# A change to a kernel

A Trainium2 kernel in Tile. Each change is traced through the code before it is run; then its result is given, and at the end why.

## The kernel

This version passes the check below. Parts that the changes do not touch are left out, as marked.

~~~python
import math
from contextlib import ExitStack
import concourse.bass as bass
import concourse.tile as tile
from concourse import mybir
from concourse.bass import ts
from concourse._compat import with_exitstack
F32 = mybir.dt.float32
AF = mybir.ActivationFunctionType
ALU = mybir.AluOpType
AX = mybir.AxisListType
PSUM = bass.MemoryType.PSUM
P = 128
C = 256
H = W = 64
N = H * W
HID = 64
NH, HD = 8, 32
CH = 512
NCH = N // CH
# ... lines 21 to 29 stand in the diff
KR, KC = BR + 4, BC + 4
KS = KC + 1
KP = KR * KS - 1
NV = 6
EPS_GN = 1e-5
EPS = 1e-6
KB = HD * 9
KW = 2 * KB + 2 * P
K_ID, K_G8, K_GM, K_CG, K_SG, K_SEL, K_END = 0, 128, 256, 260, 278, 296, 424
@with_exitstack
def conv_attention(ctx: ExitStack, tc: tile.TileContext, x, consts, kw, b1, w2, b2, b2r,
                   wkv, wq, brow, srow, wp, bp, dwb, band, out):
    nc = tc.nc
    B = x.shape[0]
# ... lines 44 to 50 stand in the diff
    op = pool("outs", 2)
    sp = pool("stats", 2)
    rotp = pool("rot", 1)
    wtp = pool("wt", 1)
    dcp = pool("scratch1", 1, space=bass.MemoryType.DRAM)
    ps = pool("ps", 5, space=PSUM)
    psk = pool("psk", 1, space=PSUM)
    pss = pool("pss", 1, space=PSUM)
    def const(name, shape, src=None):
        t = cp.tile(shape, F32, tag=name, name=name)
        if src is not None:
            nc.sync.dma_start(t, src)
        return t
    def bank(name):
        return ps.tile([P, CH], F32, tag="bank", name=name)
    def halves(a):
        return a.rearrange("(t p) n -> p t n", p=P)
# ... lines 68 to 87 stand in the diff
    gmask = ct[:, K_GM:K_GM + 4]
    cgrid = ct[:, K_CG:K_CG + 18]
    sgrid = ct[:, K_SG:K_SG + 18]
    sel = ct[:, K_SEL:K_SEL + P]
    b1_t = const("b1", [HID, 2], b1)
    w2_t = const("w2", [HID, 2 * C], w2)
    b2_t = const("b2", [P, 2], b2)
    b2r_t = const("b2r", [P, 2, HD], b2r)
    mhalf = const("mhalf", [P, 2])
    nc.gpsimd.memset(mhalf, -0.5)
    phalf = const("phalf", [P, 2])
# ... lines 99 to 105 stand in the diff
        nc.gpsimd.memset(v[:, :, HD, :], 1.0)
        vbuf.append(v)
    def gn_coefs(st, b, which):
# ... lines 109 to 149 stand in the diff
        pmod = pa[:, 2:].rearrange("p (t o) -> p t o", t=2)
        for t in range(2):
            for j in range(4):
# ... lines 153 to 159 stand in the diff
        nc.vector.tensor_add(mod, pmod, b2r_t)
# ... lines 161 to 183 stand in the diff
            hat = rotp.tile([P, 3, 18], F32, tag="hat", name=f"hat_{b}_{t}")
            nc.vector.tensor_scalar(hat[:, 0, :], u, -1.0, 0.0, ALU.mult, ALU.max)
# ... lines 186 to 192 stand in the diff
            nc.vector.tensor_mul(
                mix.rearrange("p n (y x) -> p n y x", y=3),
                hy.unsqueeze(3).to_broadcast([P, 9, 3, 3]),
                hx.unsqueeze(2).to_broadcast([P, 9, 3, 3]),
# ... lines 197 to 239 stand in the diff
                nc.sync.dma_start(d[:, :, W:CROWS], src[:, :, 0:hi])
            elif hi > N:
                nc.gpsimd.tensor_copy(d[:, :, CROWS - W:CROWS], mean)
# ... lines 243 to 254 stand in the diff
                r, dx = divmod(k, 3)
                to, of = max(0, 1 - dx), max(0, dx - 1)
                n = W - abs(dx - 1)
                for j in range(4):
                    for q in range(4):
                        nc.tensor.matmul(
                            pcs[q].rearrange("p (r w) -> p r w", w=W)[ts(j, HD), :, to:to + n],
                            lhsT=wt[ts(q, HD), j, k, :],
                            rhs=g[ts(q, HD), j, r:r + ROWS, of:of + n],
# ... lines 264 to 284 stand in the diff
    band_t = const("band", [KP, HD, BR * BC], band)
    eps_t = const("eps", [P, C])
    wscr = dcp.tile([P, 2, 3 * C], F32, tag="wraw", name="wraw")
    bscr = dcp.tile([1, 3 * C], F32, tag="braw", name="braw")
    wl = {}
    for name, src, bsrc in (("kv", wkv, brow[C:3 * C]), ("q", wq, brow[0:C])):
# ... lines 291 to 297 stand in the diff
        wsp.tile([P, C], F32, tag=k, name=f"soft{n}") for n, k in enumerate(("wkv", "wq", "bkv", "bq"))
    )
    sw = rp.tile([P, C], F32, tag="r1", name="soft4")
    nc.sync.dma_start(inv_t, srow.partition_broadcast(P))
    nc.scalar.activation(sa, inv_t, AF.Abs)
    nc.scalar.activation(se, sa, AF.Exp, scale=-1.0)
    nc.vector.tensor_scalar(su, se, 1.0, None, ALU.add)
    nc.scalar.activation(sa, su, AF.Ln)
    nc.vector.tensor_scalar(su, su, -1.0, None, ALU.add)
    nc.vector.tensor_scalar(sw, su, 1e-30, None, ALU.max)
    nc.vector.reciprocal(sw, sw)
    nc.vector.tensor_mul(sa, sa, sw)
    nc.vector.tensor_scalar(su, su, 0.0, None, ALU.is_equal)
    nc.vector.tensor_add(sa, sa, su)
    nc.vector.tensor_mul(sa, sa, se)
    nc.vector.tensor_scalar(inv_t, inv_t, 0.0, None, ALU.max)
    nc.vector.tensor_add(inv_t, inv_t, sa)
    nc.vector.reciprocal(inv_t, inv_t)
    nc.vector.tensor_scalar(eps_t, inv_t, EPS, None, ALU.mult)
    for (w, br), lo in zip(wl.values(), (0, 2 * C)):
        for t in range(2):
            nc.vector.tensor_mul(w[:, t, 0:C], w[:, t, 0:C], inv_t)
        nc.vector.tensor_mul(br[:, 0:C], br[:, 0:C], inv_t[0:1])
        n = w.shape[2]
        nc.sync.dma_start(wscr[:, :, lo:lo + n], w)
        nc.sync.dma_start(bscr[:, lo:lo + n], br)
    pb = pss.tile([P, 2], F32, tag="small", name="pb")
    for co in range(2):
        for t in range(2):
            nc.tensor.matmul(pb[:, co:co + 1], lhsT=wp_t[:, t, ts(co, P)], rhs=dwb_t[:, t:t + 1],
                             start=t == 0, stop=t == 1)
    nc.vector.tensor_add(bp_t, bp_t, pb)
    vpad = [dcp.tile([BC, H + 4, NJ, C], F32, tag=f"vpad{n}", name=f"vpad{n}") for n in range(2)]
    zt = xp.tile([BC * NJ, 2, C], F32, tag="x", name="zero")
    nc.gpsimd.memset(zt, 0.0)
    for v in vpad:
        for k in range(BC):
            for y in (0, H + 2):
# ... lines 336 to 399 stand in the diff
                nc.tensor.matmul(
                    pkv[hh],
                    lhsT=r[:, j, ts(hh, P)],
                    rhs=vbuf[n % NV][:, j, :, 4 * hh:4 * hh + 4],
                    start=T == 0, stop=T == NT - 1,
                )
        if n == NT // 2 - 1:
            kvx = sp.tile([P, 2, HD + 1, 4], F32, tag="kvx", name=f"kvx_{b}", bufs=1)
            for hh in range(2):
                nc.vector.tensor_mul(kvx[:, hh], pkv[hh], gmask.unsqueeze(1).to_broadcast([P, HD + 1, 4]))
            state[b]["kvx"] = kvx
    def load_blocks(b, n):
        quarter, c = divmod(n, KC)
        k, J = (c - 2) % BC, (c - 2) // BC
        lo, hi = max(0, -J), min(NJ, NJ - J)
        R = NR // 4 * quarter
        v = vpad[b % 2]
        at = ((k * (H + 4) + BR * R) * NJ + lo + J) * C
        nc.sync.dma_start(
            vh[c:KP:KS, ts(quarter % 2, NR // 4), lo:hi, :].rearrange("p R J n -> p R (J n)"),
            bass.AP(v.tensor, v.offset + at, [[NJ * C, KR], [BR * NJ * C, NR // 4], [1, (hi - lo) * C]]),
        )
    def depthwise(b, half, c):
        if c == 0:
            state[b]["fm"] = fmp.tile([P, 16, C], F32, tag="fm", name=f"fm_{b}_{half}")
        fm = state[b]["fm"]
        vb = vh.rearrange("p R (m j) (c h) -> p R m j c h", j=4, h=NH)
        pd = bank(f"pd_{b}_{half}_{c}").rearrange("p (k n) -> p k n", k=4)
        for k in range(4):
            for j in range(4):
                nc.tensor.matmul(
                    pd[ts(j, HD), k, :].rearrange("p (R m h) -> p R m h", R=4, m=4),
                    lhsT=band_t[:, c + k, :],
                    rhs=vb[:, :, :, j, c + k, :],
                    start=True, stop=True,
                    tile_position=(0, HD * j),
# ... lines 436 to 500 stand in the diff
                    py[:, co].rearrange("p y (J c) -> p J y c", c=BC),
                    lhsT=wp_t[:, t, ts(co, P)],
# ... lines 503 to 591 stand in the diff
    from concourse.bass_utils import run_bass_kernel_spmd
    a = {k.replace("L0_conv_", "").replace("L1_conv_", ""): np.asarray(v) for k, v in inputs.items()}
    x = a["x"]
    B = x.shape[0]
    p = np.arange(P)
    grid = np.arange(3, dtype=np.float32) - 1
    yy, xx = (v.ravel() for v in np.meshgrid(grid, grid, indexing="ij"))
    consts = np.concatenate(
        [
            np.eye(P),
            (p[:, None] // 8 == p[None, :] // 8) / 8.0,
            p[:, None] // HD == np.arange(4)[None, :],
            np.tile(np.concatenate([xx, yy]), (P, 1)),
            np.tile(np.concatenate([yy, -xx]), (P, 1)),
# ... lines 606 to 609 left out
    def by_channel(v):
        return v.reshape(NH, HD, *v.shape[1:]).swapaxes(0, 1).reshape(v.shape)
    def by_half(v):
        return v.reshape(2, P, -1).swapaxes(0, 1).reshape(P, -1)
    def column(v):
        return v.reshape(2, P).T
    wkv, bkv = a["Wkv"], a["bkv"]
    band = np.zeros((KR, KS, HD, BR, BC), np.float32)
    for r in range(BR):
        for c in range(BC):
            band[r:r + 5, c:c + 5, :, r, c] = a["dwc_w"][:, 0].transpose(1, 2, 0)
    arrays = {
        "x": x.reshape(B, C, N),
        "consts": consts,
        "kw": np.concatenate([by_half(a["base_kernel"].transpose(0, 2, 1, 3, 4).reshape(C, KB)),
                              by_half(np.concatenate([a["ap_w1"], a["meta_w1"]]).T)], axis=1),
        "b1": np.stack([a["ap_b1"], a["meta_b1"]], axis=1),
        "w2": np.concatenate([np.repeat(a["ap_w2"].T, HD, axis=1), a["meta_w2"].T], axis=1),
        "b2": column(np.repeat(a["ap_b2"], HD)),
        "b2r": np.repeat(a["meta_b2"].reshape(2, 4, 1, HD), HD, axis=2).reshape(2, P, HD).swapaxes(0, 1),
        "wkv": np.concatenate([wkv[:C], by_channel(wkv[C:])]).T,
        "wq": a["Wq"].T,
        "brow": np.concatenate([a["bq"], bkv[:C], by_channel(bkv[C:])]),
        "srow": a["scale_param"].reshape(C),
        "wp": by_channel(a["Wproj"].T),
        "bp": column(a["bproj"]),
        "dwb": column(np.repeat(a["dwc_b"], NH)),
        "band": band.reshape(KR * KS, HD, BR * BC)[:KP],
# ... lines 638 to 640 left out
    args = [
        nc.dram_tensor(k, v.shape, mybir.dt.from_np(v.dtype), kind="ExternalInput").ap()
        for k, v in arrays.items()
    ]
    out = nc.dram_tensor("out", (B, C, N), F32, kind="ExternalOutput").ap()
# ... lines 646 to 648 left out
    return r.results[0]["out"].reshape(x.shape)
~~~

## The check

Each version is built for the chip and then run in the instruction-level simulator with its race detector on. The run must end, and the outputs must be finite and agree with the reference within bounds. A version can fail by a data race, a semaphore race, a deadlock, NaN or inf, wrong values, a read of memory that it has not written, or a refusal by the build. The simulator fills memory that was never written with NaN and refuses most reads of bytes that still belong to an earlier tile. Tile gives a tile its slot at its first write; tiles of one tag take their slots in the order in which the code first writes them, while other ready work may be reordered; a deadlock over slots is found when the kernel is built. The race detector takes semaphore waits and drains, with what follows from them, as order. Queue order serves between TensorE's matmuls and transposes, except in the row-tile case below; on another engine it does not order a compute instruction's write after an earlier compute instruction's read, whatever the distance. It also counts as data races, when nothing orders them, two engines on one PSUM bank and 32-partition quadrant, reads included; two matmuls from different row tiles of one tiling mode into one bank and quadrant; and two Pool instructions in which different Q7 cores both read or both write the same 16 partitions, the cores being counted from each operand's start partition. A wait on an engine's compute instruction covers its earlier compute instructions. Most reads of SBUF or PSUM bytes last written under another tensor's name are refused, padding included.

## Change 1, to the kernel above

~~~diff
--- before.py
+++ after.py
@@ -21,9 +21,8 @@
 NT = N // P
 ROWS = CH // W
 LATE, LEAD = 3, 3
-UNITS = {4: 1, 8: 2, 12: 3}
-STATS = 9
-NXB = 2
+UNITS, SECOND = {3: 1, 7: 2, 11: 3}, 9
+STATS = {3: (0, 1), 5: (2,), 7: (3, 4), 9: (5, 6), 11: (7,)}
 CROWS = CH + 2 * W
 BR, BC = 8, 4
 NR, NJ = H // BR, W // BC
@@ -44,7 +43,7 @@
     def pool(name, bufs, **kw):
         return ctx.enter_context(tc.tile_pool(name=name, bufs=bufs, **kw))
     cp = pool("const", 1)
-    xp = pool("xin", 11)
+    xp = pool("xin", 12)
     fmp = pool("fm", 1)
     wsp = pool("ws", 1)
     rp = pool("rows", 2)
@@ -68,20 +67,25 @@
     state = {}
     def load_stats(b, i):
         if i == 0:
-            state[b] = {"x": {}, "st": sp.tile([P, 2, NCH, 6], F32, tag="st0", name=f"st0_{b}", bufs=1)}
+            state[b] = {"x": {}, "k": {}, "xs": {},
+                        "st": sp.tile([P, 2, NCH, 6], F32, tag="st0", name=f"st0_{b}", bufs=1)}
             if b > 1:
-                state[b]["xs"] = wsp.tile([P, 2, CH], F32, tag="wkv", name=f"xs_{b}")
+                state[b]["xw"] = wsp.tile([P, 2, CH], F32, tag="wkv", name=f"xs_{b}")
         if b > 1:
-            xt = state[b]["xs"]
+            xt = state[b]["xw"]
             for t in range(2):
                 nc.sync.dma_start(xt[:, t, :], x[b, ts(t, P), ts(i, CH)])
         else:
             xt = xp.tile([P, 2, CH], F32, tag="x", name=f"xs_{b}_{i}")
             nc.sync.dma_start(xt, halves(x[b])[:, :, ts(i, CH)])
+        state[b]["xs"][i] = xt
+    def take_stats(b, i):
+        xt = state[b]["xs"].pop(i)
         for t in range(2):
             nc.vector.bn_stats(state[b]["st"][:, t, i, :], xt[:, t, :])
     for i in range(NCH):
         load_stats(0, i)
+        take_stats(0, i)
     ct = const("consts", [P, K_END], consts)
     ident = ct[:, K_ID:K_ID + P]
     g8 = ct[:, K_G8:K_G8 + P]
@@ -99,7 +103,11 @@
     nc.gpsimd.memset(phalf, 0.5)
     pi2 = const("pi2", [P, 1])
     nc.gpsimd.memset(pi2, math.pi / 2)
-    xbuf = [const(f"xr{n}", [P, 4, CROWS]) for n in range(NXB)]
+    xbuf = [const("xr", [P, 4, CROWS])]
+    xbuf.append(fmp.tile([P, 16, C], F32, tag="fm", name="xr_first").rearrange("p T n -> p (T n)")
+                [:, 0:4 * CROWS].rearrange("p (g n) -> p g n", g=4))
+    def rows_of(b, u):
+        return xbuf[u % 2 if b == 0 else 0]
     vbuf = []
     for n in range(NV):
         v = const(f"v{n}", [P, 2, HD + 1, NH])
@@ -109,41 +117,46 @@
         mv = sp.tile([P, 2, 2], F32, tag="mv", name=f"mv{which}_{b}")
         for t in range(2):
             nc.vector.bn_aggr(mv[:, t, :], st[:, t])
+        yield
         mean, var = mv[:, :, 0], mv[:, :, 1]
         co = sp.tile([P, 5, 2], F32, tag=f"co{which}", name=f"co{which}_{b}")
         a, pooled, d, v, m = (co[:, k, :] for k in range(5))
         pm = pss.tile([P, 2], F32, tag="small", name=f"pm{which}_{b}")
         nc.tensor.matmul(pm, lhsT=g8, rhs=mean, start=True, stop=True)
-        yield
         nc.vector.tensor_copy(m, pm)
         nc.vector.tensor_sub(d, mean, m)
         nc.vector.tensor_mul(v, d, d)
         nc.vector.tensor_add(v, v, var)
+        yield
         pv = pss.tile([P, 2], F32, tag="small", name=f"pv{which}_{b}")
         nc.tensor.matmul(pv, lhsT=g8, rhs=v, start=True, stop=True)
-        yield
         vs = sp.tile([P, 2], F32, tag="vs", name=f"vs{which}_{b}")
         nc.vector.tensor_scalar(vs, pv, EPS_GN, None, ALU.add)
         nc.gpsimd.tensor_tensor(a, vs, mhalf, ALU.pow)
+        yield
         if which == 0:
             nc.vector.tensor_mul(pooled, d, a)
         return a, pooled, m
     def load_kernels(b):
         state[b]["kw"] = xp.tile([P, KW], F32, tag="x", name=f"kw_{b}")
         nc.sync.dma_start(state[b]["kw"], kw)
-    def modulate(b):
+    def prepare(b):
+        a, pooled, mean = yield from gn_coefs(state[b]["st"], b, 0)
         kw_t = state[b]["kw"]
         w1_t = kw_t[:, 2 * KB:KW].rearrange("p (t n) -> p t n", t=2)
-        a, pooled, mean = yield from gn_coefs(state[b]["st"], b, 0)
+        gm = rotp.tile([P, 2, 4], F32, tag="gm", name=f"gm_{b}")
+        for t in range(2):
+            nc.vector.tensor_scalar(gm[:, t, :], gmask, mean[:, t:t + 1], None, ALU.mult)
+        yield
         ph = pss.tile([HID, 2], F32, tag="small", name=f"ph_{b}")
         for k in range(2):
             for t in range(2):
                 nc.tensor.matmul(ph[:, k:k + 1], lhsT=w1_t[:, t, ts(k, HID)], rhs=pooled[:, t:t + 1],
                                  start=t == 0, stop=t == 1)
-        yield
         h = sp.tile([HID, 2], F32, tag="h", name=f"h_{b}")
         nc.vector.tensor_add(h, ph, b1_t)
         nc.vector.tensor_scalar(h, h, 0.0, None, ALU.max)
+        yield
         pa = pss.tile([P, 2 + 2 * HD], F32, tag="small", name=f"pa_{b}")
         for k in range(2):
             nc.tensor.matmul(pa[:, k:k + 1], lhsT=w2_t[:, ts(k, P)], rhs=h[:, 0:1], start=True, stop=True)
@@ -153,7 +166,6 @@
                 nc.tensor.matmul(pmod[ts(j, HD), t, :], lhsT=h[:, 1:2].to_broadcast([HID, HD]),
                                  rhs=w2_t[:, C + HD * (4 * t + j):C + HD * (4 * t + j + 1)], start=True, stop=True,
                                  tile_position=(0, HD * j))
-        yield
         z = sp.tile([P, 2], F32, tag="z", name=f"z_{b}")
         nc.vector.tensor_add(z, pa[:, 0:2], b2_t)
         mod = rotp.tile([P, 2, HD], F32, tag="mod", name=f"mod_{b}")
@@ -161,23 +173,21 @@
         nc.scalar.activation(mod, mod, AF.Tanh, scale=0.5)
         cs = sp.tile([P, 3, 2], F32, tag="cs", name=f"cs_{b}")
         nc.scalar.activation(cs[:, 2, :], z, AF.Tanh)
-        nc.vector.tensor_scalar(mod, mod, 0.5, 0.5, ALU.mult, ALU.add)
         nc.scalar.activation(cs[:, 0, :], cs[:, 2, :], AF.Sin, bias=pi2, scale=math.pi / 4)
         nc.scalar.activation(cs[:, 1, :], cs[:, 2, :], AF.Sin, scale=math.pi / 4)
-        state[b]["gn0"] = (a, mean, cs, mod, kw_t)
-    def rotate(b):
-        a, mean, cs, mod, kw_t = state[b]["gn0"]
-        wt = wtp.tile([P, 4, 9, HD], F32, tag="wt", name=f"wt_{b}")
+        yield
         edge = wtp.tile([P, NH], F32, tag="edge", name=f"edge_{b}")
-        shift = wtp.tile([P, 2, 4], F32, tag="shift", name=f"shift_{b}")
-        gm = rotp.tile([P, 2, 4], F32, tag="gm", name=f"gm_{b}")
-        for t in range(2):
-            nc.vector.tensor_scalar(gm[:, t, :], gmask, mean[:, t:t + 1], None, ALU.mult)
         pe = pss.tile([P, NH], F32, tag="small", name=f"pedge_{b}")
         nc.tensor.matmul(pe, lhsT=sel, rhs=gm.rearrange("p t j -> p (t j)"), start=True, stop=True)
         nc.vector.tensor_copy(edge, pe)
         state[b]["edge"] = edge
-        for t in range(2):
+        nc.vector.tensor_scalar(mod, mod, 0.5, 0.5, ALU.mult, ALU.add)
+        yield
+        wt = wtp.tile([P, 4, 9, HD], F32, tag="wt", name=f"wt_{b}")
+        shift = wtp.tile([P, 2, 4], F32, tag="shift", name=f"shift_{b}")
+        state[b]["wt"], state[b]["shift"] = wt, shift
+        mixes, bases, rots, sums = [], [], [], []
+        def weights(t):
             u = rotp.tile([P, 18], F32, tag="u", name=f"u_{b}_{t}")
             nc.vector.tensor_scalar(u, cgrid, cs[:, 0, t:t + 1], None, ALU.mult)
             nc.vector.scalar_tensor_tensor(u, sgrid, cs[:, 1, t:t + 1], u, ALU.mult, ALU.add)
@@ -186,7 +196,8 @@
             nc.vector.tensor_scalar(hat[:, 2, :], u, 0.0, None, ALU.max)
             nc.vector.tensor_add(u, hat[:, 0, :], hat[:, 2, :])
             nc.vector.tensor_scalar(hat[:, 1, :], u, -1.0, 1.0, ALU.mult, ALU.add)
-            mix = rotp.tile([P, 9, 9], F32, tag="mix", name=f"mix_{b}_{t}")
+            yield
+            mix = rotp.tile([P, 9, 9], F32, tag="mix", name=f"mix_{b}_{t}", bufs=2)
             hx = hat[:, :, 0:9].rearrange("p k n -> p n k")
             hy = hat[:, :, 9:18].rearrange("p k n -> p n k")
             nc.vector.tensor_scalar(hat[:, :, 9:18], hat[:, :, 9:18], a[:, t:t + 1], None, ALU.mult)
@@ -197,43 +208,66 @@
             )
             base = kw_t[:, ts(t, KB)].rearrange("p (o q) -> p o q", q=9)
             nc.gpsimd.tensor_mul(base, base, mod[:, t].unsqueeze(2).to_broadcast([P, HD, 9]))
-            rot = rotp.tile([P, 9, HD], F32, tag="rotw", name=f"rot_{b}_{t}", bufs=2)
-            for n in range(3):
-                tmp = xp.tile([P, 3, HD, 9], F32, tag="x", name=f"rtmp_{b}_{t}_{n}")
-                nc.gpsimd.tensor_mul(
-                    tmp,
-                    mix[:, 3 * n:3 * n + 3, :].unsqueeze(2).to_broadcast([P, 3, HD, 9]),
-                    base.unsqueeze(1).to_broadcast([P, 3, HD, 9]),
-                )
-                nc.vector.tensor_reduce(rot[:, 3 * n:3 * n + 3], tmp, AX.X, ALU.add)
-                if n < 2:
-                    yield
+            rots.append(rotp.tile([P, 9, HD], F32, tag="rotw", name=f"rot_{b}_{t}", bufs=2))
+            mixes.append(mix)
+            bases.append(base)
+        def products(t, n):
+            tmp = xp.tile([P, 3, HD, 9], F32, tag="x", name=f"rtmp_{b}_{t}_{n}")
+            nc.gpsimd.tensor_mul(
+                tmp,
+                mixes[t][:, 3 * n:3 * n + 3, :].unsqueeze(2).to_broadcast([P, 3, HD, 9]),
+                bases[t].unsqueeze(1).to_broadcast([P, 3, HD, 9]),
+            )
+            return tmp
+        def reduce(t, n, tmp):
+            nc.vector.tensor_reduce(rots[t][:, 3 * n:3 * n + 3], tmp, AX.X, ALU.add)
+        def finish(t):
             rs = rotp.tile([P, 3, HD], F32, tag="rsum", name=f"rsum_{b}_{t}")
-            nc.vector.tensor_reduce(rs, rot.rearrange("p (r x) o -> p x o r", x=3), AX.X, ALU.add)
-            nc.vector.tensor_add(rot[:, 4], rot[:, 4], sel[:, 0:HD])
-            for j in range(4):
+            nc.vector.tensor_reduce(rs, rots[t].rearrange("p (r x) o -> p x o r", x=3), AX.X, ALU.add)
+            sums.append(rs)
+            nc.vector.tensor_add(rots[t][:, 4], rots[t][:, 4], sel[:, 0:HD])
+        def spread(t, js):
+            for j in js:
                 for q in (t, 2 + t):
-                    nc.scalar.copy(wt[ts(q, HD), j], rot[ts(j, HD)])
-            yield
+                    nc.scalar.copy(wt[ts(q, HD), j], rots[t][ts(j, HD)])
+        def shifts(t):
             pb = pss.tile([P, 3], F32, tag="small", name=f"pbias_{b}_{t}")
             for j in range(4):
                 for dx in range(3):
-                    nc.tensor.matmul(pb[ts(j, HD), dx:dx + 1], lhsT=rs[:, dx, :], rhs=gm[:, t, j:j + 1],
+                    nc.tensor.matmul(pb[ts(j, HD), dx:dx + 1], lhsT=sums[t][:, dx, :], rhs=gm[:, t, j:j + 1],
                                      start=True, stop=True, tile_position=(0, HD * j))
             nc.vector.tensor_copy(shift[:, t, 0:3], pb)
             nc.vector.tensor_reduce(shift[:, t, 3:4], shift[:, t, 0:3], AX.X, ALU.add)
             nc.vector.tensor_scalar(shift[:, t, 3:4], shift[:, t, 3:4], -1.0, None, ALU.mult)
-        state[b]["wt"], state[b]["shift"] = wt, shift
-    def prepare(b):
-        yield from modulate(b)
+        yield from weights(0)
         yield
-        yield from rotate(b)
+        for t in range(2):
+            for n in range(3):
+                tmp = products(t, n)
+                if n == 0 and t == 1:
+                    spread(0, (2, 3))
+                    shifts(0)
+                yield
+                reduce(t, n, tmp)
+                if n == 0 and t == 0:
+                    yield from weights(1)
+                if n == 2:
+                    finish(t)
+                    yield
+                    spread(t, (0, 1))
+                    if t == 0:
+                        continue
+                    yield
+                    spread(1, (2, 3))
+                    shifts(1)
+                else:
+                    yield
     def load_rows(b, u):
         for q in range(4):
             i, t = 2 * u + q // 2, q % 2
             src = x[b, ts(t, P)].rearrange("(g c) n -> c g n", g=4)
             lo, hi = CH * i - W, CH * (i + 1) + W
-            d = xbuf[u % NXB][ts(q, HD)]
+            d = rows_of(b, u)[ts(q, HD)]
             mean = state[b]["edge"][ts(q, HD), ts(t, 4)].unsqueeze(2).to_broadcast([HD, 4, W])
             if lo < 0:
                 nc.gpsimd.tensor_copy(d[:, :, 0:W], mean)
@@ -243,12 +277,10 @@
                 nc.sync.dma_start(d[:, :, 0:CROWS - W], src[:, :, lo:N])
             else:
                 nc.sync.dma_start(d, src[:, :, lo:hi])
-    def conv0(b, u):
-        wt, shift = state[b]["wt"], state[b]["shift"]
-        if u == 0:
-            state[b]["st1"] = sp.tile([P, 2, NCH, 6], F32, tag="st1", name=f"st1_{b}")
-        g = xbuf[u % NXB].rearrange("p g (r w) -> p g r w", w=W)
-        pcs = [bank(f"pc_{b}_{u}_{q}") for q in range(4)]
+    def convolve(b, u):
+        wt = state[b]["wt"]
+        g = rows_of(b, u).rearrange("p g (r w) -> p g r w", w=W)
+        pcs = state[b]["pc"] = [bank(f"pc_{b}_{u}_{q}") for q in range(4)]
         order = (4, 3, 5, 1, 0, 2, 7, 6, 8)
         with tc.manual_schedule(engines={mybir.EngineType.PE}):
             for k in order:
@@ -264,21 +296,25 @@
                             start=k == order[0], stop=k == order[-1],
                             tile_position=(HD * q, HD * j),
                         )
-        for s in range(2):
-            i = 2 * u + s
-            xt = state[b]["x"][i] = xp.tile([P, 2, CH], F32, tag="x", name=f"x_{b}_{i}")
-            for t in range(2):
-                nc.scalar.activation(xt[:, t, :], pcs[2 * s + t], AF.Identity, bias=shift[:, t, 3:4])
-                e = xt[:, t, :].rearrange("p (r w) -> p r w", w=W)[:, :, 0:W:W - 1]
-                nc.vector.tensor_add(e, e, shift[:, t, 0:3:2].unsqueeze(1).to_broadcast([P, ROWS, 2]))
-                nc.vector.bn_stats(state[b]["st1"][:, t, i, :], xt[:, t, :])
+    def evict(b, u, q):
+        i, t = 2 * u + q // 2, q % 2
+        if t == 0:
+            state[b]["x"][i] = xp.tile([P, 2, CH], F32, tag="x", name=f"x_{b}_{i}")
+        nc.scalar.activation(state[b]["x"][i][:, t, :], state[b]["pc"][q], AF.Identity,
+                             bias=state[b]["shift"][:, t, 3:4])
+    def settle(b, u, q):
+        i, t = 2 * u + q // 2, q % 2
+        if u == 0 and q == 0:
+            state[b]["st1"] = sp.tile([P, 2, NCH, 6], F32, tag="st1", name=f"st1_{b}")
+        xt, shift = state[b]["x"][i], state[b]["shift"]
+        e = xt[:, t, :].rearrange("p (r w) -> p r w", w=W)[:, :, 0:W:W - 1]
+        nc.vector.tensor_add(e, e, shift[:, t, 0:3:2].unsqueeze(1).to_broadcast([P, ROWS, 2]))
+        nc.vector.bn_stats(state[b]["st1"][:, t, i, :], xt[:, t, :])
     load_kernels(0)
-    for _ in modulate(0):
+    for _ in prepare(0):
         pass
-    for _ in rotate(0):
-        pass
-    for n in range(NXB):
-        load_rows(0, n)
+    for u in range(2):
+        load_rows(0, u)
     wp_t = const("wp", [P, 2, C], halves(wp))
     bp_t = const("bp", [P, 2], bp)
     dwb_t = const("dwb", [P, 2], dwb)
@@ -291,7 +327,7 @@
         n = src.shape[1]
         w = xp.tile([P, 2, n], F32, tag="x", name=f"wl{name}")
         nc.sync.dma_start(w, halves(src))
-        br = rp.tile([1, n], F32, tag="r0", name=f"bl{name}", bufs=4)
+        br = rp.tile([1, n], F32, tag="r0", name=f"bl{name}", bufs=5)
         nc.sync.dma_start(br, bsrc.unsqueeze(0))
         wl[name] = (w, br)
     inv_t, sa, se, su = (
@@ -336,64 +372,84 @@
                 nc.sync.dma_start(v[k, y:y + 2].rearrange("y j n -> j y n"), zt[0:NJ])
     vh = const("vh", [KP, NR // 2, NJ, C])
     nc.gpsimd.memset(vh, 0.0)
-    def fold(b, name):
+    def fold_load(b, name):
         lo, n = (0, 2 * C) if name == "kv" else (2 * C, C)
-        a, m = state[b]["gn1"]
         w = wsp.tile([P, 2, n], F32, tag=f"w{name}", name=f"w{name}_{b}")
         nc.sync.dma_start(w, wscr[:, :, lo:lo + n])
         br = wsp.tile([P, n], F32, tag=f"b{name}", name=f"b{name}_{b}")
         nc.sync.dma_start(br, bscr[0, lo:lo + n].partition_broadcast(P))
-        for t in range(2):
-            nc.vector.tensor_scalar(w[:, t, :], w[:, t, :], a[:, t:t + 1], None, ALU.mult)
+        state[b][name] = (w, br)
+    def fold_scale(b, name):
+        w, _ = state[b][name]
+        for t in range(2):
+            nc.vector.tensor_scalar(w[:, t, :], w[:, t, :], state[b]["gn1"][0][:, t:t + 1], None, ALU.mult)
+    def fold_shift(b, name):
+        w, br = state[b][name]
+        n = br.shape[1]
         pb = bank(f"pb{name}_{b}")
         for t in range(2):
-            nc.tensor.matmul(pb[:, 0:n], lhsT=m[:, t:t + 1].to_broadcast([P, P]), rhs=w[:, t, :], start=t == 0, stop=t == 1)
+            nc.tensor.matmul(pb[:, 0:n], lhsT=state[b]["gn1"][1][:, t:t + 1].to_broadcast([P, P]), rhs=w[:, t, :],
+                             start=t == 0, stop=t == 1)
         nc.vector.tensor_sub(br, br, pb[:, 0:n])
-        state[b][name] = (w, br)
     def norm1(b):
         a, _, m = yield from gn_coefs(state[b]["st1"], b, 1)
         state[b]["gn1"] = (a, m)
-        fold(b, "kv")
+        fold_scale(b, "kv")
         yield
-    def focus(r, name, eng, inverse):
-        s = sp.tile([P, 4, 2], F32, tag="s", name=f"s_{name}", bufs=5)
-        s2, s6, f = s[:, 0, :], s[:, 1, :], s[:, 2, :]
-        nc.vector.scalar_tensor_tensor(r, r, 0.0, eps_t.unsqueeze(1).to_broadcast([P, 2, C]), ALU.max, ALU.add)
-        r2 = rp.tile([P, 2, C], F32, tag="r1", name=f"r2_{name}")
+        fold_shift(b, "kv")
+    def focus(r, name):
+        return {"r": r, "name": name, "s": sp.tile([P, 4, 2], F32, tag="s", name=f"s_{name}", bufs=5)}
+    def relu(f):
+        nc.vector.scalar_tensor_tensor(f["r"], f["r"], 0.0, eps_t.unsqueeze(1).to_broadcast([P, 2, C]),
+                                       ALU.max, ALU.add)
+    def squares(f, k):
+        if k == 0:
+            f["r2"] = rp.tile([P, 2, C], F32, tag="r1", name=f"r2_{f['name']}")
         for j in range(2):
-            nc.scalar.activation(r2[:, j, :], r[:, j, :], AF.Square, accum_out=s2[:, j:j + 1])
-        eng.tensor_mul(r, r2, r)
+            nc.scalar.activation(f["r2"][:, j, :], f["r"][:, j, :], AF.Square, accum_out=f["s"][:, k, j:j + 1])
+    def cube(f):
+        nc.gpsimd.tensor_mul(f["r"], f["r2"], f["r"])
+    def ratio(f, inverse):
+        s2, s6, q = (f["s"][:, k, :] for k in range(3))
+        over, under = (s6, s2) if inverse else (s2, s6)
+        nc.vector.reciprocal(q, under)
+        nc.vector.tensor_mul(q, q, over)
+    def root(f):
+        nc.gpsimd.tensor_tensor(f["s"][:, 3, :], f["s"][:, 2, :], phalf, ALU.pow)
+    def key_products(b, n, j):
+        w, _ = state[b]["kv"]
+        if j == 0:
+            r = rp.tile([P, 2, C], F32, tag="r0", name=f"rk_{b}_{n}", bufs=5)
+            state[b]["k"][n] = focus(r, f"k_{b}_{n}")
+            state[b]["k"][n]["pm"] = []
+        T = 2 * n + j
+        pm = bank(f"pk_{b}_{T}")
+        for t in range(2):
+            nc.tensor.matmul(pm, lhsT=state[b]["x"][n // 2][:, t, T % BC:CH:BC], rhs=w[:, t, :],
+                             start=t == 0, stop=t == 1)
+        state[b]["k"][n]["pm"].append(pm)
+    def key_bias(b, n, j):
+        _, br = state[b]["kv"]
+        f = state[b]["k"][n]
+        pm = f["pm"][j]
+        nc.vector.tensor_add(f["r"][:, j, :], pm[:, 0:C], br[:, 0:C])
+        if j == 1:
+            relu(f)
+        nc.vector.tensor_add(vbuf[n % NV][:, j, 0:HD, :].rearrange("p c h -> p (c h)"), pm[:, C:2 * C], br[:, C:2 * C])
+    def key_store(b, n):
         for j in range(2):
-            nc.scalar.activation(r2[:, j, :], r[:, j, :], AF.Square, accum_out=s6[:, j:j + 1])
-        over, under = (s6, s2) if inverse else (s2, s6)
-        nc.vector.reciprocal(f, under)
-        nc.vector.tensor_mul(f, f, over)
-        nc.gpsimd.tensor_tensor(s[:, 3, :], f, phalf, ALU.pow)
-        return s[:, 3, :]
-    def keys(b, n):
-        w, br = state[b]["kv"]
-        xt = state[b]["x"][n // 2]
-        v = vbuf[n % NV]
-        r = rp.tile([P, 2, C], F32, tag="r0", name=f"rk_{b}_{n}", bufs=4)
+            k, y = (2 * n + j) % BC, ROWS * (n // 2) + 2
+            nc.sync.dma_start(vpad[b % 2][k, y:y + ROWS].rearrange("y j n -> (y j) n"),
+                              vbuf[n % NV][:, j, 0:HD, :].rearrange("p c h -> p (c h)"))
+    def key_scale(b, n):
+        f = state[b]["k"][n]
         for j in range(2):
-            T = 2 * n + j
-            pm = bank(f"pk_{b}_{T}")
-            for t in range(2):
-                nc.tensor.matmul(pm, lhsT=xt[:, t, T % BC:CH:BC], rhs=w[:, t, :], start=t == 0, stop=t == 1)
-            nc.vector.tensor_add(r[:, j, :], pm[:, 0:C], br[:, 0:C])
-            nc.vector.tensor_add(v[:, j, 0:HD, :].rearrange("p c h -> p (c h)"), pm[:, C:2 * C], br[:, C:2 * C])
-            k, y = T % BC, ROWS * (n // 2) + 2
-            nc.sync.dma_start(vpad[b % 2][k, y:y + ROWS].rearrange("y j n -> (y j) n"),
-                              v[:, j, 0:HD, :].rearrange("p c h -> p (c h)"))
-        f = focus(r, f"k_{b}_{n}", nc.gpsimd, False)
-        for j in range(2):
-            nc.scalar.mul(r[:, j, :], r[:, j, :], f[:, j:j + 1])
-        state[b].setdefault("k", {})[n] = r
+            nc.scalar.mul(f["r"][:, j, :], f["r"][:, j, :], f["s"][:, 3, j:j + 1])
     def values(b, n):
         if n == 0:
             state[b]["pkv"] = [psk.tile([P, HD + 1, 4], F32, tag=f"kv{hh}", name=f"pkv{hh}_{b}") for hh in range(2)]
         pkv = state[b]["pkv"]
-        r = state[b]["k"].pop(n)
+        r = state[b]["k"].pop(n)["r"]
         for j in range(2):
             T = 2 * n + j
             for hh in range(2):
@@ -436,65 +492,69 @@
                 )
         nc.scalar.copy(fm[:, :, c * NH:(c + 4) * NH].rearrange("p T (k h) -> p k T h", k=4),
                        pd.rearrange("p k (T h) -> p k T h", h=NH))
-    def blocked(b, i, R):
-        xq = op.tile([P, 2, 2 * P], F32, tag="xq", name=f"xq_{b}_{i}_{R}", bufs=1)
+    def blocked(b, m):
+        i, R = divmod(m, 2)
+        xq = op.tile([P, 2, 2 * P], F32, tag="xq", name=f"xq_{b}_{m}")
         xt = state[b]["x"][i].rearrange("p t (y R J c) -> p t R J y c", y=BR, R=2, c=BC)
         for t in range(2):
             nc.scalar.copy(xq[:, t, :].rearrange("p (J y c) -> p J y c", y=BR, c=BC), xt[:, t, R])
-        return xq
-    def queries(b, i, R):
-        xq = blocked(b, i, R)
-        w, br = state[b]["q"]
-        name = f"{b}_{i}_{R}"
-        pq = bank(f"pq_{name}").rearrange("p (j n) -> p j n", j=2)
+        state[b]["xq"][m] = xq
+    def query_products(b, m):
+        xq, (w, _) = state[b]["xq"].pop(m), state[b]["q"]
+        pq = bank(f"pq_{b}_{m}").rearrange("p (j n) -> p j n", j=2)
         for j in range(2):
             for t in range(2):
                 nc.tensor.matmul(pq[:, j, :], lhsT=xq[:, t, ts(j, P)], rhs=w[:, t, :],
                                  start=t == 0, stop=t == 1)
-        r = rp.tile([P, 2, C], F32, tag="r0", name=f"rq_{name}", bufs=4)
-        nc.vector.tensor_add(r, pq, br.unsqueeze(1).to_broadcast([P, 2, C]))
-        return r, focus(r, f"q_{name}", nc.vector, True)
-    def turn(b, i, R, r3):
-        pt = bank(f"pt_{b}_{i}_{R}").rearrange("p (t j n) -> p t j n", t=2, j=2)
+        f = focus(rp.tile([P, 2, C], F32, tag="r0", name=f"rq_{b}_{m}", bufs=5), f"q_{b}_{m}")
+        f["pq"] = pq
+        state[b]["f"][m] = f
+    def query_bias(b, m):
+        f = state[b]["f"][m]
+        nc.vector.tensor_add(f["r"], f["pq"], state[b]["q"][1].unsqueeze(1).to_broadcast([P, 2, C]))
+        relu(f)
+    def turn(b, m):
+        pt = bank(f"pt_{b}_{m}").rearrange("p (t j n) -> p t j n", t=2, j=2)
         for j in range(2):
             for t in range(2):
-                nc.tensor.transpose(pt[:, t, j, :], r3[:, j, ts(t, P)], ident)
-        qT = op.tile([P, 2, 2, P], F32, tag="qT", name=f"qT_{b}_{i}_{R}", bufs=1)
-        nc.scalar.copy(qT, pt)
-        return qT
-    def attend(b, i, R, f, qT):
-        name = f"{b}_{i}_{R}"
-        kvx, fm = state[b]["kvx"], state[b]["fm"]
-        z = op.tile([P, 2, NH], F32, tag="zz", name=f"zz_{name}")
+                nc.tensor.transpose(pt[:, t, j, :], state[b]["f"][m]["r"][:, j, ts(t, P)], ident)
+        state[b]["pt"] = pt
+    def turned(b, m):
+        qT = op.tile([P, 2, 2, P], F32, tag="qT", name=f"qT_{b}_{m}", bufs=1)
+        nc.scalar.copy(qT, state[b]["pt"])
+        state[b]["qT"] = qT
+    def attend(b, m):
+        kvx, fm, qT = state[b]["kvx"], state[b]["fm"], state[b]["qT"]
+        factor = state[b]["f"].pop(m)["s"][:, 3, :]
+        z = op.tile([P, 2, NH], F32, tag="zz", name=f"zz_{b}_{m}")
         pns = []
         for j in range(2):
-            pn = psk.tile([P, HD + 1, NH], F32, tag=f"kv{j}", name=f"pn_{name}_{j}")
+            pn = psk.tile([P, HD + 1, NH], F32, tag=f"kv{j}", name=f"pn_{b}_{m}_{j}")
             for hh in range(2):
                 nc.tensor.matmul(pn[:, :, 4 * hh:4 * hh + 4], lhsT=qT[:, hh, j, :], rhs=kvx[:, hh],
                                  start=True, stop=True)
-            nc.vector.scalar_tensor_tensor(z[:, j, :], f[:, j:j + 1].to_broadcast([P, NH]), EPS, pn[:, HD, :],
+            nc.vector.scalar_tensor_tensor(z[:, j, :], factor[:, j:j + 1].to_broadcast([P, NH]), EPS, pn[:, HD, :],
                                            ALU.mult, ALU.add)
             pns.append(pn)
         nc.vector.reciprocal(z, z)
-        os = []
+        state[b]["o"] = []
         for j in range(2):
-            o = op.tile([P, HD, NH], F32, tag="o", name=f"o_{name}_{j}")
+            o = op.tile([P, HD, NH], F32, tag="o", name=f"o_{b}_{m}_{j}")
             nc.vector.tensor_mul(o, pns[j][:, 0:HD, :], z[:, j, :].unsqueeze(1).to_broadcast([P, HD, NH]))
             o = o.rearrange("p c h -> p (c h)")
-            nc.gpsimd.tensor_add(o, o, fm[:, 4 * (i % 4) + 2 * R + j, :])
-            os.append(o)
-        return os
-    def turn_back(b, i, R, os):
-        po = bank(f"po_{b}_{i}_{R}").rearrange("p (t j n) -> p t j n", t=2, j=2)
+            nc.gpsimd.tensor_add(o, o, fm[:, 2 * (m % NCH) + j, :])
+            state[b]["o"].append(o)
+    def turn_back(b, m):
+        po = bank(f"po_{b}_{m}").rearrange("p (t j n) -> p t j n", t=2, j=2)
         for j in range(2):
             for t in range(2):
-                nc.tensor.transpose(po[:, t, j, :], os[j][:, ts(t, P)], ident)
-        oT = op.tile([P, 2, 2 * P], F32, tag="oT", name=f"oT_{b}_{i}_{R}", bufs=1)
+                nc.tensor.transpose(po[:, t, j, :], state[b]["o"][j][:, ts(t, P)], ident)
+        oT = op.tile([P, 2, 2 * P], F32, tag="oT", name=f"oT_{b}_{m}", bufs=1)
         nc.scalar.copy(oT.rearrange("p t (j n) -> p t j n", j=2), po)
-        return oT
-    def project(b, i, R, oT):
-        xt = state[b]["x"][i].rearrange("p t (y R n) -> p t R y n", y=BR, R=2)
-        py = bank(f"py_{b}_{i}_{R}").rearrange("p (t y n) -> p t y n", t=2, y=BR)
+        state[b]["oT"] = oT
+    def project(b, m):
+        oT = state[b]["oT"]
+        py = bank(f"py_{b}_{m}").rearrange("p (t y n) -> p t y n", t=2, y=BR)
         for co in range(2):
             for t in range(2):
                 nc.tensor.matmul(
@@ -503,89 +563,224 @@
                     rhs=oT[:, t, :].rearrange("p (J y c) -> p J y c", y=BR, c=BC),
                     start=t == 0, stop=t == 1,
                 )
+        state[b]["py"] = py
+    def add_up(b, m):
+        i, R = divmod(m, 2)
+        xt = state[b]["x"][i].rearrange("p t (y R n) -> p t R y n", y=BR, R=2)
         for co in range(2):
-            nc.vector.scalar_tensor_tensor(xt[:, co, R], py[:, co], bp_t[:, co:co + 1], xt[:, co, R],
+            nc.vector.scalar_tensor_tensor(xt[:, co, R], state[b]["py"][:, co], bp_t[:, co:co + 1], xt[:, co, R],
                                            ALU.add, ALU.add)
+    def store(b, m):
+        i, R = divmod(m, 2)
         if R == 1:
             nc.sync.dma_start(halves(out[b])[:, :, ts(i, CH)], state[b]["x"].pop(i))
-    def attention(b, q, each):
-        o = {}
-        n = 2 * NCH
-        for p in range(n + 2):
-            if p - 1 in q:
-                qT = turn(b, (p - 1) // 2, (p - 1) % 2, q[p - 1][0])
-            if p + 1 < n:
-                q[p + 1] = queries(b, (p + 1) // 2, (p + 1) % 2)
-            each(p, 0)
-            if p - 2 in o:
-                oT = turn_back(b, (p - 2) // 2, p % 2, o.pop(p - 2))
-            if p - 1 in q:
-                o[p - 1] = attend(b, (p - 1) // 2, (p - 1) % 2, q.pop(p - 1)[1], qT)
-            if p >= 2:
-                project(b, (p - 2) // 2, p % 2, oT)
-            each(p, 1)
-    def convolve(b, u):
-        conv0(b, u)
-        if u + NXB < NCH // 2:
-            load_rows(b, u + NXB)
+    def more_stats(b, i):
+        take_stats(b, i)
+        if i + 1 < NCH:
+            load_stats(b, i + 1)
     for u in range(NCH // 2):
         convolve(0, u)
+        for q in range(4):
+            evict(0, u, q)
+            settle(0, u, q)
+        if u < 2:
+            load_rows(0, u + 2)
+    fold_load(0, "kv")
     for _ in norm1(0):
         pass
-    for b in range(B):
+    NP = NT // 2
+    def key_step(b, n, made):
+        k = state[b]["k"]
+        key_products(b, n, 0)
+        if n >= 2:
+            ratio(k[n - 2], False)
+            root(k[n - 2])
+        if n >= 1:
+            squares(k[n - 1], 0)
+            cube(k[n - 1])
+        if n >= 2:
+            key_scale(b, n - 2)
+        key_bias(b, n, 0)
+        next(made, None)
+        key_products(b, n, 1)
+        if n >= 1:
+            squares(k[n - 1], 1)
+        key_bias(b, n, 1)
+        if n >= LATE:
+            values(b, n - LATE)
+        next(made, None)
+    def between(b, more):
+        k, f = state[b]["k"], state[b]["f"]
+        query_products(b, 0)
+        if more:
+            convolve(b + 1, 0)
+        ratio(k[NP - 2], False)
+        root(k[NP - 2])
+        squares(k[NP - 1], 0)
+        cube(k[NP - 1])
+        key_scale(b, NP - 2)
+        query_bias(b, 0)
+        blocked(b, 2)
+        squares(k[NP - 1], 1)
+        ratio(k[NP - 1], False)
+        root(k[NP - 1])
+        key_scale(b, NP - 1)
+        squares(f[0], 0)
+        cube(f[0])
+        query_products(b, 1)
+        query_bias(b, 1)
+        for n in range(NP - LATE, NP):
+            values(b, n)
+        if more:
+            for q in range(4):
+                evict(b + 1, 0, q)
+        squares(f[0], 1)
+        squares(f[1], 0)
+        if more:
+            load_rows(b + 1, 1)
+            if b + 2 < B:
+                load_stats(b + 2, 0)
+        for c in range(0, HD, 4):
+            depthwise(b, 0, c)
+        if more:
+            for q in range(4):
+                settle(b + 1, 0, q)
+    def attention_step(b, p, chain):
         more = b + 1 < B
-        first = 0 if b == 0 else LEAD
-        start = 4 if b == 0 else LEAD
-        for n in range(first, NT // 2):
-            if n == first:
-                fold(b, "q")
-            keys(b, n)
-            if n >= LATE:
-                values(b, n - LATE)
-            if more and b == 0 and n < start:
-                for i in (2 * n, 2 * n + 1):
-                    load_stats(1, i)
-            if 6 <= n < 14:
-                load_blocks(b, 2 * n - 12)
-                load_blocks(b, 2 * n - 11)
-            if more and n >= start:
-                if n == start:
-                    load_kernels(b + 1)
-                    made = prepare(b + 1)
-                next(made, None)
-                if n in (12, 13):
-                    load_rows(b + 1, n - 12)
-        if more:
+        f = state[b]["f"]
+        n = p - NP + 1 if more else -1
+        u = UNITS.get(p - 1) if more else None
+        if p - 1 < NP:
+            ratio(f[p - 1], True)
+            root(f[p - 1])
+        if u:
+            evict(b + 1, u, 0)
+        if p >= 3:
+            add_up(b, p - 3)
+        if p - 1 < NP:
+            turn(b, p - 1)
+            turned(b, p - 1)
+        if u:
+            evict(b + 1, u, 1)
+            settle(b + 1, u, 0)
+            settle(b + 1, u, 1)
+        if p < NP:
+            cube(f[p])
+        if p + 1 < NP:
+            query_products(b, p + 1)
+            query_bias(b, p + 1)
+        if chain and p < NP - 1:
+            next(chain, None)
+        if n >= 0:
+            k = state[b + 1]["k"]
+            key_products(b + 1, n, 0)
+            key_products(b + 1, n, 1)
+            if n == 2:
+                ratio(k[0], False)
+                root(k[0])
+            if n >= 1:
+                squares(k[n - 1], 0)
+                cube(k[n - 1])
+            key_bias(b + 1, n, 0)
+            key_bias(b + 1, n, 1)
+        if u:
+            evict(b + 1, u, 2)
+        if p == SECOND:
+            for c in range(0, HD, 4):
+                depthwise(b, 1, c)
+            if b + 2 < B:
+                for i in STATS[p]:
+                    more_stats(b + 2, i)
+        if p >= 2:
+            turn_back(b, p - 2)
+        if u:
+            evict(b + 1, u, 3)
+        if p + 2 < NP:
+            blocked(b, p + 2)
+        if p < NP:
+            squares(f[p], 1)
+        if p + 1 < NP:
+            squares(f[p + 1], 0)
+        if n == 2:
+            key_scale(b + 1, 0)
+        if n >= 1:
+            squares(k[n - 1], 1)
+        if p - 1 < NP:
+            attend(b, p - 1)
+        if p >= 2:
+            project(b, p - 2)
+        if u:
+            settle(b + 1, u, 2)
+            settle(b + 1, u, 3)
+        if chain:
+            next(chain, None)
+        if p <= NCH:
+            load_blocks(b, 2 * p + 14)
+            load_blocks(b, 2 * p + 15)
+        if p >= 3:
+            store(b, p - 3)
+        if n >= 1:
+            key_store(b + 1, n - 1)
+        if more and p in UNITS:
+            u = UNITS[p]
+            convolve(b + 1, u)
+            if u < 3:
+                load_rows(b + 1, u + 1)
+        if b + 2 < B and p in STATS and p != SECOND:
+            for i in STATS[p]:
+                more_stats(b + 2, i)
+    with tc.manual_schedule():
+        fold_load(0, "q")
+        made = iter(())
+        for b in range(B):
+            more = b + 1 < B
+            state[b]["f"], state[b]["xq"] = {}, {}
+            for n in range(0 if b == 0 else LEAD, NP):
+                if b == 0 and n < 4:
+                    load_stats(1, 2 * n)
+                    load_stats(1, 2 * n + 1)
+                if b == 0 and n == 4:
+                    load_kernels(1)
+                    made = prepare(1)
+                key_step(b, n, made)
+                if b == 0 and n < 4:
+                    take_stats(1, 2 * n)
+                    take_stats(1, 2 * n + 1)
+                if n >= 1:
+                    key_store(b, n - 1)
+                if b > 0 and n == LEAD:
+                    fold_load(b, "q")
+                if n == 5:
+                    fold_scale(b, "q")
+                if n == 6:
+                    fold_shift(b, "q")
+                if 7 <= n < 15:
+                    load_blocks(b, 2 * n - 14)
+                    load_blocks(b, 2 * n - 13)
+                if more and n == 11:
+                    load_rows(b + 1, 0)
+                if n >= NP - 2:
+                    blocked(b, n - NP + 2)
+            key_store(b, NP - 1)
             for _ in made:
                 pass
-            convolve(b + 1, 0)
-        q = {0: queries(b, 0, 0)}
-        for c in range(0, HD, 4):
-            depthwise(b, 0, c)
-            if c % 8 == 4 and c // 8 < LATE:
-                values(b, NT // 2 - LATE + c // 8)
-        def each(p, late):
-            if late and p < 8:
-                load_blocks(b, 2 * p + 16)
-                load_blocks(b, 2 * p + 17)
-            if not late and p == 9:
-                for c in range(0, HD, 4):
-                    depthwise(b, 1, c)
-            if not more:
-                return
-            if p in (13, 14):
-                if p == 13 and not late:
-                    state[b]["next"] = norm1(b + 1)
-                next(state[b]["next"], None)
-            if not late:
-                if STATS <= p < STATS + NCH and b + 2 < B:
-                    load_stats(b + 2, p - STATS)
-                if p > 2 * NCH - 2:
-                    keys(b + 1, p - 2 * NCH + 1)
-            elif p in UNITS:
-                convolve(b + 1, UNITS[p])
-        attention(b, q, each)
-        del state[b]
+            between(b, more)
+            chain = None
+            for p in range(1, NP + 2):
+                if more and p == 12:
+                    fold_load(b + 1, "kv")
+                if more and p == 13:
+                    chain = norm1(b + 1)
+                    next(chain)
+                if b + 2 < B and p == NP - 1:
+                    made = prepare(b + 2)
+                    load_kernels(b + 2)
+                attention_step(b, p, chain if p >= 13 else None)
+                if p >= NP - 1:
+                    next(made, None)
+            add_up(b, NP - 1)
+            store(b, NP - 1)
+            del state[b]
 def kernel(**inputs):
     import numpy as np
     import concourse.bacc as bacc
~~~

### Trace

1. Hunks in order.
- Constants: `UNITS` shifts, `SECOND` is added, `STATS` becomes a map; `NXB` goes.
- Pool `xin`: 11 to 12 slots.
- `load_stats` loses its `bn_stats`, which moves to `take_stats`; `xw` sits in tag `wkv`.
- `xbuf[1]` becomes a view of tile `xr_first` in tag `fm`.
- `gn_coefs` yields move. `modulate` and `rotate` merge into `prepare`; `mix` gets 2 slots.
- `conv0` splits into `convolve`, `evict`, `settle`.
- `r0`: 4 to 5 slots; `xq`: 1 to 2.
- `fold`, `focus`, `keys`, `queries`, `attention` split into stages.
- The main loop runs under `tc.manual_schedule()`, so slots and order follow the code.

2. Space. `xr1` gave [4, 640] fp32 = 10240 bytes per partition. Growth: one `x` slot 4096, one `r0` slot 2048, one `xq` slot 2048, one `mix` slot 324 (352 padded): 8544 in all. `xr_first` has the shape of `fm`, and 4·640 = 2560 of its 4096 elements are used. Space shrinks. PSUM stays 5 + 2 + 1 banks.

3. Does any read of `xbuf[1]` outlive its slot? `rows_of` returns `xbuf[u % 2 if b == 0 else 0]`, so only (0,1) and (0,3) use it. `load_rows(0, 3)` follows `convolve(0, 1)`, and `convolve(0, 3)` ends in the setup loop. The next `fm` tile is written by `depthwise(0, 0, 0)` in `between(0)`. Later images have one buffer: `load_rows(b + 1, 0)` at n = 11, convolve in `between`, then `load_rows(b + 1, 1)`, convolve at p = 3, and so on. Each load follows its reader.

4. Is `edge` set before `load_rows(b + 1, 0)`? Yields in `prepare`: three in `gn_coefs`, one after `gm`, one after `h`, one after the Sin calls, then `edge` is set and the seventh comes. For b = 0 two calls per n from n = 4 give 16 by n = 11. For later b, three calls at p = 15..17 precede 18 more. The whole generator needs 24 resumptions; `for _ in made` finishes it before `between` reads `wt` and `shift`. Spreads cover j 0..3 and q (0,2), (1,3), hence all of `wt`.

5. Tag `small`, one slot: can two tiles overlap in code order? `pm`, `pv`, `ph`, `pa`, `pe` and `pbias` are each written and read before the next yield. `norm1` resumes at p = 13 (three times) and p = 14 (twice), ending with `fold_shift`; `prepare(b + 2)` first resumes at p = 15. No overlap, and `kv` is ready before `key_products` at p = 15.

6. Banks, five slots. `between`: `pq0` plus four `pc` fill five; the last pk tiles were read by `key_bias(15)`. `query_products(b, 1)` comes after `query_bias(b, 0)`. The pd tiles follow the evicts and `query_bias(b, 1)`. End of step 3: `py` plus four `pc`, again five. Step 4: `evict(…, 0)` and `add_up` precede `turn`; `turned` and `evict(…, 1)` precede the query; `turn_back` comes after `evict(…, 2)`. At p = 17 the two pk tiles are read before po is written. Every slot needed has its reader earlier in the code, so no cycle arises here.

7. Tag `x`, twelve slots. b = 0, n = 0..3: eight x tiles plus two to four `xs`, at most 12. Then `kw` and one rtmp: ten. `evict(1, 0, …)`: ten. Step 4: `evict` makes x_2 and x_3 while the eight tiles of b live, as `store(b, 1)` is later: 8 + 4 = 12. Step 8: six plus six. Step 12: four plus eight. At p = 15 `load_kernels(b + 2)`: two (after stores at 12 and 14) plus eight plus one = 11. It fits exactly at the peaks.

8. Do `r0`, `r1`, `s` and `wkv` fit? `query_bias(b, 1)` writes its tile while keys 13, 14, 15 and rq_0 live: five of five. In the loop there are four. `r1`: `squares(f[p], 1)` is issued before `squares(f[p + 1], 0)`, so two suffice. `s`: k14, k15, f0, f1 in `between`, four of five. `wkv`: xw is written after `key_products(b, 15, 1)`, and its last `take_stats` is at p = 11, while `fold_load(b + 1, "kv")` comes at p = 12. The lists 0,1 / 2 / 3,4 / 5,6 / 7 take each chunk once, with the next load after it. All fit.

9. Does the pipeline keep the arithmetic? key_step n: `ratio(k[n - 2])`, `squares(k[n - 1], 0)`, `cube`, `key_scale(n - 2)`, `squares(k[n - 1], 1)`, `values(n - 3)`. `between` scales 14 and 15 before `values` 13..15. Across images, p = 15..17 make keys 0..2 and scale 0; n = 3 takes the ratio of k[1] and the squares of k[2]. Queries: f[p] is cubed in step p, then squared, its ratio is taken in p + 1, then `attend`. `turn(p - 1)` reads the cubed r. `attend` uses `2 * (m % NCH) + j`, which equals 4·(i%4) + 2R + j. The order is preserved.

10. vh and vpad. `load_blocks` at n = 7 wants quarter 0, padded rows 0..19, image rows to 17, chunk 2, keys to 5; `key_store(6)` has been issued. Quarter 1 starts at n = 11 and needs rows to 33, keys to 9; 10 is stored. Blocks 16..31 load at p = 1..8, after `depthwise(b, 0, …)`, and `depthwise(b, 1, …)` runs at p = 9 before `attend(8)`. The columns are whole and current.

11. Races. `pc` is read by ScalarE alone, `pk` and `pq` by VectorE, `pt` by ScalarE. Per the Trainium skill's PSUM page, different engines on one bank and quadrant collide; each tile has its own bank, and Tile orders writer and reader. The row tiles of `convolve` keep one bank per q. The new Pool `cube` for queries works in SBUF on all 128 partitions from partition 0, so cores keep their own slices; GpSimd never sees PSUM there. `pkv` accumulates in a bank where no other group starts until `kvx` is read.

12. `load_stats(1, …)` and `prepare(1)` lost their `more` guard. That matters only at B = 1; the batch size is not printed, and the branches for b > 1 point to more. The nested `manual_schedule` in `convolve` rests on builder behaviour not printed, so nothing is concluded from it.

13. Weighing: no certain fault was met. The riskiest new access is the twelfth `x` slot at step 4 under fixed order; the line `xp = pool("xin", 12)` against the count of step 7 closes it. The remaining risk is a miscounted slot or the nested schedule. The forecast is that the version passes.

Verdict before the run: it passes the check (chance of passing: 77 in 100).

### Result

The version passed the check. It also gave the right result on a Trainium2 chip.

## Why change 1 passed

A near version deadlocked:

~~~text
DeadlockException: Deadlock detected!
Tile mix_1_1_1493 (needed by I-1495, InstTensorTensor from kernel.py::204) is waiting for a slot of tag 'mix' of pool 'rot' (bufs=1); all of that tag's slots are held by mix_1_0_1433.
If the tiles on a line above must be live at the same time, raise bufs= for their tag or give some of them another tag.
  line 841, in kernel: with tile.TileContext(nc) as tc:
~~~

From that version to this one:

~~~diff
--- before.py
+++ after.py
@@ -198,5 +198,5 @@
             nc.vector.tensor_scalar(hat[:, 1, :], u, -1.0, 1.0, ALU.mult, ALU.add)
             yield
-            mix = rotp.tile([P, 9, 9], F32, tag="mix", name=f"mix_{b}_{t}")
+            mix = rotp.tile([P, 9, 9], F32, tag="mix", name=f"mix_{b}_{t}", bufs=2)
             hx = hat[:, :, 0:9].rearrange("p k n -> p n k")
             hy = hat[:, :, 9:18].rearrange("p k n -> p n k")
~~~

The easiest place to break is the interleaving inside `prepare`. With `n == 0 and t == 0`, the code runs `yield from weights(1)` right after `reduce(0, 0, tmp)`. That writes `mix_{b}_1` while `products(0, 1)` and `products(0, 2)` still have to read `mixes[0]`. Two `mix` tiles are therefore live at once, and `name=f"mix_{b}_{t}", bufs=2` gives each its own slot.

Without that argument the near version's `mix` tag has one slot. Its message says `mix_1_1_1493`, needed by the `InstTensorTensor` I-1495, waits for a slot held by `mix_1_0_1433`. The holder's remaining readers stand later in code order than the waiting write, and here the manual schedule fixes each engine's order: on Pool they stand behind `root(k[8])`, which needs `ratio(k[8])`, and that stands behind the waiting write on VectorE, so the build stops. The first image has the same interleaving, but the message names image 1. Image 1's `prepare(1)` runs under `with tc.manual_schedule():`; `prepare(0)` stands outside it, where ready products may likely move ahead (not isolated by a run).

The other tags of this chain close by code order: `u` and `hat` of t = 0 are read before `weights(1)` writes them again, `rotw` has `bufs=2`, and `shifts(0)` reads `sums[0]` before `finish(1)` writes the next `rsum`.

The deciding rule, that a tile waits until its tag's slot is released, comes from the message and the code.

The trace in hindsight. The forecast was right, but no step tested the place that decides it: step 2 only counts `mix` as bytes, and step 8's "All fit" covers other tags.

Step 7's "eight x tiles plus two to four `xs`" is a bound, not what the code order needs: in code order `take_stats(1, 2 * n + 1)` precedes the next pair's load, so only two must live at once, ten in all.

Step 8 is false in "k14, k15, f0, f1 in `between`, four of five": `key_scale(b, NP - 1)` precedes `squares(f[0], 0)`, so in `between` at most two `s` tiles live together; the peak is three, in `attention_step`, where `squares(f[p + 1], 0)` precedes `attend(b, p - 1)`.

The peaks of twelve `x` tiles at p = 4, 8 and 12 recount correctly. The pass settles the doubt in step 12 about the nested schedule; step 12 rested on unprinted builder behaviour and batch size.

To carry over. When a generator is re-staged so that the next item's setup runs before the last readers of the current one, list for each tag the tiles live at that point and compare with `bufs`, above all where a manual schedule fixes the order.
